# Quantile aggregation over dilated graph neighbour lists, with layer norm and MLP

A Trainium2 kernel in Tile, and a series of changes to it. Each change is traced through the code, then its result is given.

`list_path` runs generator streams under a planner, `Plan`, which keeps a clock per engine and at each turn resumes the stream with the earliest start, ties going to the lower rank. A `Job` gathers neighbour rows into `A` by indirect DMA, adds `HUGE` to removed rows, and sorts each list with vector min and max operations between `A` and `other`, which lies in PSUM for short lists and in SBUF for long ones. The sorted entries are multiplied by quantile weights `w`, summed and transposed by matmuls into `pt`, passed through a two-layer MLP and scattered to the output rows. Tile inserts the semaphores and assigns slots. For many tiles that stay live across yields, a `users` count, `free` and `room` keep the planned order within the slots of its tag.

## The inputs

The reference program's inputs, by name, type and shape:

~~~text
x: float32 [16, 1024, 64]
adj: float32 [16, 1024, 1024]
nodemask: bool [16, 1024]
L1_gnn_W1: float32 [64, 128]
L1_gnn_b1: float32 [128]
L1_gnn_W2: float32 [128, 64]
L1_gnn_b2: float32 [64]
~~~

## The kernel

This version passes the check below. Parts that the changes do not touch are left out, as marked.

~~~python
import math
from contextlib import ExitStack
from types import SimpleNamespace
import concourse.bass as bass
import concourse.tile as tile
from concourse import mybir
from concourse._compat import with_exitstack
F32 = mybir.dt.float32
BF = mybir.dt.bfloat16
HF = mybir.dt.float16
I32 = mybir.dt.int32
U8 = mybir.dt.uint8
AF = mybir.ActivationFunctionType
OP = mybir.AluOpType
AX = mybir.AxisListType
P = 128
EPS = 1e-5
T_THRESH = 10.0
FAR = 8192.0
BIG = 2048.0
HUGE = 1.0e30
QUANTILES = ((0.25, 0.25), (0.75, 0.25), (0.5, 0.5))
GB = 4
SUB = 32
NSEG = 4
STEPS = (16, 20, 24, 32)
CLS = 15 + len(STEPS) + 1
CAPS = (
    [0, 15, 10, 8, 7, 7, 6] + [5] * 4 + [4] * 4 + [3] * 6 + [2] * 6 + [1] * 5
)
LONG = (88, 31, 24, 20)
LSEG = 8
LCAPS = (24, 16, 16, 16)
LSUB = 8
MOST = 8
# ... lines 36 to 50 left out
SHORT = {
# ... lines 52 to 60 left out
}
def runs_of(left):
    left, runs = sorted(left), []
    while left:
        best = left[:1]
        for s in sorted({x - left[0] for x in left[1:]}):
            run = left[:1]
            while run[-1] + s in left:
                run.append(run[-1] + s)
            if len(run) > len(best):
                best = run
        runs.append((best[0], best[1] - best[0] if len(best) > 1 else 1, len(best), 1, 1))
        left = [x for x in left if x not in best]
    return runs
def grids_of(left):
# ... lines 76 to 97 left out
    return grids
def numbers(run):
    first, d1, n1, d2, n2 = run
    return [first + d2 * k2 + d1 * k1 for k2 in range(n2) for k1 in range(n1)]
GOES = {
# ... lines 103 to 113 left out
GOES_LONG = {
# ... lines 115 to 119 left out
def network(n, width):
# ... lines 121 to 131 left out
    for layer in reversed(layers):
        kinds, after = {}, {}
        rule = dict(zip(sorted({(at[i], at[j]) for i, j, _, _ in layer}), next(rules, "")))
        for i, j, lo, hi in layer:
# ... lines 136 to 141 left out
            for turn, (op, x, copy) in enumerate(results):
                kinds.setdefault((turn, op == OP.max, ai, aj, j - i, copy), []).append(i)
                after[x] = copy
        for x, copy in after.items():
            at[x] = copy
        for (_, is_max, *kind), left in sorted(kinds.items()):
            cover = grids_of if rule else runs_of
            ops.extend((OP.max if is_max else OP.min, *kind, run) for run in cover(left))
    return spread(ops, width), count, at
def spread(ops, width):
    left, order = list(ops), []
    clock, ready = 0.0, {}
    while left:
        best, reads, writes = None, set(), set()
        for k, (op, ai, aj, dist, copy, run) in enumerate(left):
            run = numbers(run)
            near = {(ai, i) for i in run} | {(aj, i + dist) for i in run}
            out = {(copy, i + (dist if op == OP.max else 0)) for i in run}
            if not (near & writes or out & (reads | writes)):
                begin = max(clock, *(ready.get(key, 0.0) for key in near))
                if best is None or begin < best[0]:
                    best = begin, k, out
            reads |= near
            writes |= out
        begin, k, out = best
        clock = begin + 0.07 + len(numbers(left[k][5])) * width * 1.04e-3
        ready.update((key, clock + 0.15) for key in out)
        order.append(left.pop(k))
    return order
INF = float("inf")
BREATH = 0.8
AHEAD = 16
SLACK = 2.0
LOOSE = 7.0
class Timed:
    def __init__(self, plan, name, engine):
        self._plan, self._name, self._engine = plan, name, engine
    def __getattr__(self, op):
        def call(*args, **kwargs):
            ins = getattr(self._engine, op)(*args, **kwargs)
            self._plan.note(self._name, op, args, kwargs)
            return ins
        return call
class Plan:
    def __init__(self, nc):
        names = {"vector": "DVE", "scalar": "ACT", "tensor": "PE", "gpsimd": "POOL", "sync": "SP"}
        self.nc = SimpleNamespace(
            **{attr: Timed(self, name, getattr(nc, attr)) for attr, name in names.items()}
        )
        self.clock = dict.fromkeys([*names.values(), "DMA"], 0.0)
        self.ready, self.used, self.users = {}, {}, {}
        self.slots, self.streams = {}, []
        self.last = self.own = None
    def tile(self, pool, shape, dtype, name, bufs, users=0):
        res = pool.tile(shape, dtype, name=name, bufs=bufs)
        self.slots.setdefault(name, []).append(res.tensor.name)
        self.users[res.tensor.name] = users
        return res
    def release(self, tile_):
        self.users[tile_.tensor.name] -= 1
    def room(self, name, bufs):
        tiles = self.slots.get(name, ())
        if len(tiles) < bufs:
            return 0.0
        old = tiles[-bufs]
        return INF if self.users[old] else max(self.used.get(old, 0.0), self.ready.get(old, 0.0))
    def at(self, *tiles):
        return max(self.ready.get(t.tensor.name, INF) for t in tiles)
    def note(self, engine, op, args, kwargs):
# ... lines 211 to 246 left out
        return start
    def add(self, stream, rank):
        need = next(stream, None)
        if need is not None:
            self.streams.append([need, rank, stream])
    def run(self, done=lambda: False):
        while self.streams and not done():
            def begin(entry):
                (engine, when, *own), rank, _ = entry
                rank = rank() if callable(rank) else rank
                return max(self.clock[engine], when()), own[0](rank) if own else rank
            entry = min(self.streams, key=begin)
            assert begin(entry)[0] < INF, "streams wait for one another"
            entry[0] = next(entry[2], None)
            if entry[0] is None:
                self.streams.remove(entry)
# ... lines 263 to 274 left out
):
    nc = tc.nc
    B = x.shape[0]
    flags = ctx.enter_context(tc.tile_pool(name="flags", bufs=1))
    go = flags.tile([P, 1], I32, name="go")
# ... lines 280 to 286 left out
def list_path(ctx, tc, x, adj, nodemask, w1, b1, w2, b2, out, go):
    nc = tc.nc
    B, N, C = x.shape
    H = w1.shape[1]
    CO = w2.shape[1]
    NT = N // P
    HALF = 512
    BPH = HALF // P
    NG = B // GB
    TS = N + 1
    W = C + 2
    PW = W // 2
    REC = 8 * NSEG + 2
    X1 = W
    R0 = X1 + C
    RW = R0 + REC
    NTAU = N // SUB
    NF = NG + NG + len(LONG)
    consts = ctx.enter_context(tc.tile_pool(name="consts", bufs=1))
    dram = ctx.enter_context(tc.tile_pool(name="dram", bufs=1, space=bass.MemoryType.DRAM))
    grp = ctx.enter_context(tc.tile_pool(name="grp", bufs=2))
    gat = ctx.enter_context(tc.tile_pool(name="gat", bufs=3))
    tiny = ctx.enter_context(tc.tile_pool(name="tiny", bufs=2))
    mlp = ctx.enter_context(tc.tile_pool(name="mlp", bufs=2))
    ps_t = ctx.enter_context(tc.tile_pool(name="ps_t", bufs=2, space=bass.MemoryType.PSUM))
    ps_s = ctx.enter_context(tc.tile_pool(name="ps_s", bufs=3, space=bass.MemoryType.PSUM))
    ps_o = ctx.enter_context(tc.tile_pool(name="ps_o", bufs=1, space=bass.MemoryType.PSUM))
    diff = consts.tile([P, P], I32, name="diff")
    nc.gpsimd.iota(diff, pattern=[[1, P]], base=0, channel_multiplier=-1)
    ident = consts.tile([P, P], F32, name="ident")
    nc.vector.tensor_scalar(ident, diff, 0.0, None, op0=OP.is_equal)
    off_diag = consts.tile([P, P], HF, name="off_diag")
    nc.vector.tensor_scalar(off_diag, diff, 0.0, None, op0=OP.not_equal)
    earlier = consts.tile([P, P], BF, name="earlier")
    nc.vector.tensor_scalar(earlier, diff, 0.0, None, op0=OP.is_gt)
    ones = consts.tile([P, P], BF, name="ones")
    nc.vector.memset(ones, 1.0)
    ones_f = consts.tile([P, P], F32, name="ones_f")
    nc.vector.memset(ones_f, 1.0)
    col = grp.tile([P, N], I32, name="gat_rows", bufs=1)
    nc.gpsimd.iota(col, pattern=[[1, N]], base=0, channel_multiplier=0)
    col_f = consts.tile([P, N], F32, name="col_f")
    nc.vector.tensor_copy(col_f, col)
    zero = consts.tile([P, 1], BF, name="zero")
    nc.vector.memset(zero, 0.0)
    zeros = zero.to_broadcast([P, N])
    place1 = consts.tile([P, P], F32, name="place1")
    nc.vector.tensor_scalar(place1, col[:, :P], 1.0, None, op0=OP.add)
    cls_i = grp.tile([P, N], I32, name="gat_rows", bufs=1)[:, :CLS * NT]
    cls_i = cls_i.rearrange("p (c t) -> p c t", t=NT)
    nc.gpsimd.iota(cls_i, pattern=[[-1, CLS], [0, NT]], base=CLS - 1, channel_multiplier=0)
    cls = consts.tile([P, CLS, NT], F32, name="cls")
    nc.vector.tensor_copy(cls, cls_i)
    row_i = consts.tile([P, NT], I32, name="row_i")
    nc.gpsimd.iota(row_i, pattern=[[P, NT]], base=0, channel_multiplier=1)
    row_f = consts.tile([P, NT], F32, name="row_f")
    nc.vector.tensor_copy(row_f, row_i)
    part = consts.tile([P, 1], I32, name="part")
    nc.gpsimd.iota(part, pattern=[[0, 1]], base=0, channel_multiplier=1)
    which = consts.tile([P, 2], I32, name="which")
    nc.vector.tensor_scalar(which[:, 1:2], part, 3, None, op0=OP.logical_shift_right)
    nc.vector.tensor_scalar(which[:, 0:1], which[:, 1:2], GB - 1, None, op0=OP.bitwise_and)
    toff = consts.tile([P, 2], F32, name="toff")
    nc.vector.tensor_scalar(toff, which, float(TS), None, op0=OP.mult)
    noff = consts.tile([P, 2], F32, name="noff")
    nc.vector.tensor_scalar(noff, which, float(N), None, op0=OP.mult)
    caps = consts.tile([P, NTAU], F32, name="caps")
    for t, cap in enumerate(CAPS):
        nc.vector.memset(caps[:, t:t + 1], float(cap if t else N))
    w1_sb = consts.tile([2 * C, H], F32, name="w1_sb")
    nc.sync.dma_start(w1_sb[:C, :], w1)
    nc.sync.dma_start(w1_sb[C:, :], w1)
    w2_sb = consts.tile([H, CO], F32, name="w2_sb")
    nc.sync.dma_start(w2_sb, w2)
    b1_sb = consts.tile([H, 1], F32, name="b1_sb")
    nc.sync.dma_start(b1_sb, b1.rearrange("(h o) -> h o", o=1))
    b2_sb = consts.tile([1, 4 * CO], F32, name="b2_sb")
    for k in range(4):
        nc.sync.dma_start(b2_sb[:, k * CO:(k + 1) * CO], b2.rearrange("(o c) -> o c", o=1))
    taus = consts.tile([P, len(QUANTILES)], F32, name="taus")
    for k, (tau, wt) in enumerate(QUANTILES):
        nc.vector.memset(taus[:, k:k + 1], tau)
    wt0 = consts.tile([P, 1], F32, name="wt0")
    nc.vector.memset(wt0, QUANTILES[0][1])
    before = consts.tile([P, NT], F32, name="before")
    nc.vector.tensor_scalar(before, col_f[:, :NT], -float(P), None, op0=OP.mult)
    idle = consts.tile([P, 1], F32, name="idle")
    turn = consts.tile([P, 1], F32, name="turn")
    ovf = consts.tile([P, NF], F32, name="ovf")
    nc.vector.memset(ovf, 0.0)
    tab = dram.tile([B * TS, W], F32, name="tab")
    srt = [dram.tile([GB * N, RW], F32, name=f"srt{g}") for g in range(NG)]
    none = consts.tile([B, W], F32, name="none")
# ... lines 380 to 416 left out
    def dilation(m, mask, T):
        skip = tiny.tile([P, 2, T], F32, name="skip")
        half = tiny.tile([P, T], I32, name="half")
        nc.vector.tensor_scalar(half, m, 1.0, None, op0=OP.add)
        nc.vector.tensor_scalar(half, half, 1, None, op0=OP.logical_shift_right)
        far = tiny.tile([P, T], F32, name="far")
        nc.vector.tensor_scalar(far, m, T_THRESH, None, op0=OP.is_gt)
        nc.vector.tensor_tensor(far, far, mask, OP.mult)
        nc.vector.tensor_scalar(far, far, -FAR, FAR, op0=OP.mult, op1=OP.add)
        nc.vector.tensor_tensor(skip[:, 0, :], far, half, OP.add)
        nc.vector.tensor_scalar(skip[:, 1, :], skip[:, 0, :], 2.0, None, op0=OP.mult)
        return skip
    def index_of(dst, src, scale, offset):
        nc.vector.tensor_scalar(dst, src, scale, offset, op0=OP.mult, op1=OP.add)
    batch = [
# ... lines 432 to 434 left out
    def known(st, *names):
        return max(at(st[name]) if name in st else INF for name in names)
    def loads(pool, now):
        def nodes(st, b):
            yield "SP", lambda: room("xt", 3)
            st["xt"] = new(pool, [P, NT, C], F32, "xt", 3, users=1)
            nc.sync.dma_start(st["xt"], x[b].rearrange("(t p) c -> p t c", p=P))
            st["mrow"] = new(tiny, [NT, P], U8, "mrow", 3)
            nc.sync.dma_start(st["mrow"], nodemask[b].rearrange("(t p) -> t p", p=P))
# ... lines 444 to 487 left out
    def listing(pool, now):
# ... lines 489 to 498 left out
        for b, st in enumerate(batch):
            now[0] = b
            for t in range(NT):
# ... lines 502 to 513 left out
                st["listed"] += 1
    def turned(st, hf, k, h2, pt):
        yield "ACT", lambda: at(pt)
        nc.scalar.copy(
            st["att"][hf][:, h2 * BPH:(h2 + 1) * BPH, k * P:(k + 1) * P],
            pt.rearrange("p (q i) -> p q i", i=P),
        )
        free(pt)
        st["copied"][hf] += 1
# ... lines 523 to 584 left out
    def channels(pool, now):
        for b, st in enumerate(batch):
            now[0] = b
            row = lambda: st["row"]
            yield "DVE", lambda: known(st, "row") if st["residual"] == 2 else INF
            yield from normed(row()[:, :, :C], row()[:, :, X1:R0])
            nc.sync.dma_start(
                tab[b * TS:b * TS + N, :].rearrange("(t p) w -> p t w", p=P), row()[:, :, :W]
            )
            st["normed"] = True
    def endings(pool, now):
        first = lambda rank: rank - 3000
        for b, st in enumerate(batch):
# ... lines 598 to 626 left out
            K = CLS * NT
# ... lines 628 to 653 left out
            progress["batches"] = b + 1
    def gather(dst, src, idx):
        nc.gpsimd.indirect_dma_start(
            out=dst, out_offset=None, in_=src,
            in_offset=bass.IndirectOffsetOnAxis(ap=idx, axis=0),
        )
    def scatter(dst, src, idx, others):
        if plan.last is others:
            nc.gpsimd.memset(turn, 0.0)
        ins = nc.gpsimd.indirect_dma_start(
            out=dst, out_offset=bass.IndirectOffsetOnAxis(ap=idx, axis=0),
            in_=src, in_offset=None,
        )
        for other in others:
            tc.declare_no_dep(ins.ins, other, reason="rows of their own")
        others.append(ins.ins)
        plan.last = others
    class Job:
        def __init__(self, pool, n, T, keys, idx, node, mask, nodes_i, table, S, g, name="places",
                     bufs=4, rank=0):
            self.__dict__.update(locals())
            self.short = pool is gat
        def run(self):
            n, T, pool, short = self.n, self.T, self.pool, self.short
            since = []
            own = () if short else (lambda rank: self.rank,)
            pace = lambda: since[0] + 1.3 * len(since) if not short else 0.0
            yield "POOL", lambda: max(
                at(self.idx), room(self.name, self.bufs), room("S", 4) if short else 0.0
            ), *own
            A = self.A = new(pool, [P, n, T, W], F32, self.name, self.bufs, users=1)
            progress["ahead"] += T * (n - 1)
            if short:
                mine = self.S
                self.S = new(pool, [P, T, C], F32, "S", 4, users=1)
                nc.sync.dma_start(self.S, mine[:, :, :C])
                self.residual = mine[:, :, X1:R0]
            for t in range(T):
                for k in range(n - 1):
                    if t or k:
                        yield "POOL", pace, *own
                    since.append(since[0] if since else plan.clock["POOL"])
                    gather(A[:, k + 1, t, :], self.table, self.idx[:, t, k:k + 1])
                    progress["ahead"] -= 1
            yield "DVE", lambda: max(
                at(A, self.S) + SLACK, room("prod", 2) if short else 0.0,
                room("other" if short else "long_other", 1),
            ), self.later
            yield from self.sort()
        def later(self, rank):
            return rank - 900 if progress["ahead"] < AHEAD else rank + 2000
        def urgent(self):
            return -1000 if progress["ahead"] < AHEAD else 5000
        def sort(self):
            n, T, pool, short, A, S = self.n, self.T, self.pool, self.short, self.A, self.S
            name = "" if short else "l"
            bufs = 2 if short else 1
            rem = new(pool, [P, n - 1, T, 2], F32, name + "rem2", bufs)
            nc.vector.tensor_tensor(
                rem, A[:, 1:, :, C:],
                self.node.unsqueeze(1).unsqueeze(3).to_broadcast([P, n - 1, T, 2]), OP.is_equal,
            )
            gone = new(pool, [P, n - 1, T], F32, name + "gone", bufs)
            nc.vector.tensor_tensor(gone, rem[:, :, :, 0], rem[:, :, :, 1], OP.max)
            ok = new(pool, [P, n - 1, T], F32, name + "ok", bufs)
            nc.vector.scalar_tensor_tensor(
                ok, self.keys.rearrange("p t k -> p k t"), 0.0, gone, op0=OP.is_gt,
                op1=OP.subtract,
            )
            valid = new(pool, [P, T], F32, name + "valid", bufs)
            nc.vector.tensor_reduce(valid, ok.rearrange("p k t -> p t k"), AX.X, OP.add)
            ops, count, copies = network(n, T * C)
            K = len(QUANTILES)
            q = new(pool, [P, K, T], F32, name + "q", bufs)
            nc.vector.tensor_tensor(
                q, taus.unsqueeze(2).to_broadcast([P, K, T]),
                valid.unsqueeze(1).to_broadcast([P, K, T]), OP.mult,
            )
            u = new(pool, [P, K, count, T], F32, name + "wu", 1)
            nc.vector.tensor_tensor(
                u, col_f[:, :count].unsqueeze(1).unsqueeze(3).to_broadcast([P, K, count, T]),
                q.unsqueeze(2).to_broadcast([P, K, count, T]), OP.subtract,
            )
            vals = A[:, 1:, :, :].rearrange("p k t w -> p (k t) w")[:, :, :C]
            nc.vector.scalar_tensor_tensor(
                vals,
                gone.rearrange("p k t -> p (k t)").unsqueeze(2).to_broadcast([P, (n - 1) * T, C]),
                HUGE, vals, op0=OP.mult, op1=OP.add,
            )
            if short:
                Bt = new(ps_o, [P, 3 * HALF], F32, "other", 1, users=1)
                other = Bt[:, :n * T * C].rearrange("p (k t c) -> p k t c", k=n, t=T)
            else:
                other = Bt = new(pool, [P, n, T, C], F32, "long_other", 1, users=1)
            yield "ACT", lambda: at(u) + SLACK
            nc.scalar.activation(u, u, AF.Abs)
            nc.scalar.activation(u, u, AF.Relu, bias=wt0, scale=-QUANTILES[0][1])
            def places(copy, run, shift=0):
                first, d1, n1, d2, n2 = run
                first += shift
                if copy == 2:
                    return S[:, :, :C].unsqueeze(1)
                src = A if copy == 0 else other
                if n2 == 1:
                    return src[:, first:first + d1 * (n1 - 1) + 1:d1, :, :C]
                one = src[:, first, 0, :C]
                row = src.shape[3]
                return bass.AP(
                    tensor=one.tensor, offset=one.offset,
                    ap=[one.ap[0], [d2 * row, n2], [d1 * row, n1], one.ap[1]],
                )
            done, since = {}, 0.0
            begin = plan.clock["DVE"]
            for op, ai, aj, dist, copy, run in ops:
                each = numbers(run)
                near = [(ai, i) for i in each] + [(aj, i + dist) for i in each]
                soon = max(done.get(key, begin) for key in near)
                yield "DVE", lambda: soon, self.later
                a = places(ai, run)
                c = places(aj, run, dist)
                shift = dist if op == OP.max else 0
                dst = places(copy, run, shift)
                plan.own = soon
                nc.vector.tensor_tensor(dst, a, c, op)
                plan.own = None
                done.update(((copy, i + shift), plan.clock["DVE"] + 0.15) for i in each)
                if not short:
                    since += 0.07 + len(each) * T * C * 1.04e-3
                    if since > BREATH:
                        nc.vector.memset(idle, 0.0)
                        since = 0.0
            yield "DVE", lambda: at(u) + SLACK, self.later
            w = new(pool, [P, count, T], F32, name + "w", bufs)
            nc.vector.tensor_tensor(w, u[:, 0, :, :], u[:, 1, :, :], OP.add)
            nc.vector.scalar_tensor_tensor(w, u[:, 2, :, :], 2.0, w, op0=OP.mult, op1=OP.add)
            total = max(count + 1, 4)
            prod = None
            if short:
                prod = new(pool, [P, T, total, C], F32, "prod", 2, users=1)
                if count + 1 < total:
                    nc.vector.memset(prod[:, :, count + 1:, :], 0.0)
            for copy in range(2):
                for run in runs_of([k for k in range(count) if copies[k] == copy]):
                    first, step, number = run[:3]
                    sl = slice(first, first + step * (number - 1) + 1, step)
                    src = places(copy, run)
                    nc.vector.tensor_tensor(
                        prod[:, :, sl, :].rearrange("p t k c -> p k t c") if short else src, src,
                        w[:, sl, :].unsqueeze(3).to_broadcast([P, number, T, C]), OP.mult,
                    )
            if short:
                free(A)
                free(Bt)
                yield "ACT", lambda: at(S)
                nc.scalar.copy(prod[:, :, count, :], S[:, :, :C])
                free(S)
                terms = [
                    [prod[:, t, k:min(k + 2, total), :].rearrange("p k c -> p (k c)")
                     for k in (0, *range(4, total, 2), 2)]
                    for t in range(T)
                ]
                plan.add(self.layers(terms, [prod]), self.urgent)
            else:
                terms = [[places(copies[k], (k, 1, 1, 1, 1))[:, 0, 0, :] for k in range(count)]
                         + [S[:, 0, :C]]]
                plan.add(self.layers(terms, [A, Bt]), -1000)
        def layers(self, terms, sources):
            T, R = self.T, terms[0][0].shape[1]
            yield "PE", lambda: max(at(*sources) + LOOSE, room("y", 5), room("pt", 2))
            y = new(mlp, [P, T, CO], F32, "y", 5, users=1)
            x1 = y
            if self.short:
                nc.sync.dma_start(x1, self.residual)
            else:
                x1 = self.S[:, :, X1:R0]
            for t0 in range(0, T, 4):
                ts = range(t0, min(t0 + 4, T))
                M = len(ts) * P
                if t0:
                    yield "PE", lambda: room("pt", 2)
                pt = new(ps_t, [P, HALF], F32, "pt", 2, users=1)
                for i, t in enumerate(ts):
                    for k, term in enumerate(terms[t]):
                        nc.tensor.matmul(
                            pt[:term.shape[1], i * P:(i + 1) * P], term, ident,
                            start=(k == 0), stop=(k == len(terms[t]) - 1),
                        )
                if t0 + 4 >= T:
                    for tile_ in sources:
                        free(tile_)
                yield "ACT", lambda: max(at(pt) + SLACK, room("ot", 2))
                ot = new(mlp, [2 * C, HALF], F32, "ot", 2)
                nc.scalar.copy(ot[:R, :M], pt[:R, :M])
                free(pt)
                yield "PE", lambda: max(at(ot) + SLACK, room("ps_small", 3))
                ph = new(ps_s, [P, HALF], F32, "ps_small", 3, users=1)
                nc.tensor.matmul(ph[:, :M], w1_sb[:R, :], ot[:R, :M], start=True, stop=True)
                yield "ACT", lambda: max(at(ph) + SLACK, room("hid", 2))
                hid = new(mlp, [H, HALF], F32, "hid", 2)
                nc.scalar.activation(hid[:, :M], ph[:, :M], AF.Relu, bias=b1_sb)
                free(ph)
                yield "PE", lambda: max(at(hid) + SLACK, room("ps_small", 3))
                py = new(ps_s, [P, HALF], F32, "ps_small", 3, users=1)
                pv = py[:, :len(ts) * CO].rearrange("p (t c) -> p t c", c=CO)
                nc.tensor.matmul(
                    py[:, :len(ts) * CO], ones_f[:1, :], b2_sb[:, :len(ts) * CO],
                    start=True, stop=False,
                )
                for i, t in enumerate(ts):
                    nc.tensor.matmul(
                        pv[:, i, :], hid[:, i * P:(i + 1) * P], w2_sb, start=False,
                        stop=(i == len(ts) - 1),
                    )
                yield "DVE", lambda: at(py) + LOOSE
                for i, t in enumerate(ts):
                    nc.vector.scalar_tensor_tensor(
                        y[:, t, :], pv[:, i, :], self.mask[:, t:t + 1], x1[:, t, :],
                        op0=OP.mult, op1=OP.add,
                    )
                free(py)
            for t in range(T):
                yield "POOL", lambda: at(y) + LOOSE
                scatter(out_rows, y[:, t, :], self.nodes_i[:, t:t + 1], scatters)
            free(y)
            progress["jobs"][self.g] += 1
    def group(g):
        yield "SP", lambda: 0.0 if progress["batches"] >= (g + 1) * GB and (
            g < 2 or progress["jobs"][g - 2] == len(set(CAPS[1:]))
        ) else INF
        R = (g + 1) * GB
        table = tab[:R * TS, :]
        recs = new(grp, [P, NTAU, REC], F32, "recs", 2)
        tiles = srt[g].rearrange("(t p) w -> p t w", p=P)
        nc.sync.dma_start(recs, tiles[:, :, R0:])
        yield "DVE", lambda: at(recs)
        lists = recs[:, :, :8 * NSEG]
        node = recs[:, :, REC - 2]
        mask = recs[:, :, REC - 1]
        nodes = new(grp, [P, NTAU], F32, "nodes", 1)
        nc.vector.tensor_scalar(
            nodes, node, noff[:, 0:1], float(g * GB * N), op0=OP.add, op1=OP.add
        )
        nodes_i = new(grp, [P, NTAU], I32, "nodes_i", 2)
        nc.vector.tensor_copy(nodes_i, nodes)
        yield "POOL", lambda: at(nodes_i)
        full = new(grp, [P, N], F32, "gat_rows", 1)
        gather(full, adj_rows, nodes_i[:, 0:1])
        yield "DVE", always
        found = new(grp, [P, NTAU, 8 * NSEG], BF, "gfound", 1)
        nc.vector.tensor_scalar(found, lists, 0.0, None, op0=OP.is_gt)
        m = tiny.tile([P, NTAU], F32, name="gm")
        nc.vector.tensor_reduce(m, found, AX.X, OP.add)
        over = tiny.tile([P, NTAU], F32, name="over")
        nc.vector.tensor_reduce(
            over, found.rearrange("p t (s e) -> p t s e", e=8)[:, :, :, 7], AX.X, OP.max
        )
        nc.vector.memset(over[:, 0:1], 0.0)
        big = tiny.tile([P, NTAU], F32, name="big")
# ... lines 912 to 914 left out
        base = tiny.tile([P, 1], F32, name="gbase")
        nc.vector.tensor_scalar(base, toff[:, 0:1], float(g * GB * TS), None, op0=OP.add)
        basep = tiny.tile([P, 1], F32, name="gbasep")
        nc.vector.tensor_scalar(basep, base, float(PW), float(C // 2), op0=OP.mult, op1=OP.add)
        based = tiny.tile([P, 1], F32, name="gbased")
        nc.vector.tensor_scalar(based, base, float(N), None, op0=OP.add)
        drop = new(tiny, [P, 2, 2], F32, "drop", 2)
        keys = new(grp, [P, NTAU, 16], F32, "keys", 2)
        nc.vector.memset(keys, 0.0)
        left = tiny.tile([P, 8 * NSEG], F32, name="left")
        for t in range(1, NTAU):
            nc.vector.max(out=keys[:, t, :8], in_=lists[:, t, :])
            if CAPS[t] > 8:
# ... lines 928 to 932 left out
            if t % 8 == 0:
                yield "DVE", always
        assert all(cap <= T_THRESH for cap in CAPS[2:])
        skip = dilation(m[:, 1:2], mask[:, 1:2], 1)
        hit = tiny.tile([P, 2, 16], F32, name="hit")
# ... lines 938 to 949 left out
        index_of(didx, node[:, 0:2], float(PW), basep)
        idx = new(grp, [P, NTAU, 16], I32, "idx", 2)
        index_of(idx, keys, -1.0, based)
        yield "DVE", lambda: at(full)
        nc.vector.scalar_tensor_tensor(
            full, col_f, node[:, 0:1], full, op0=OP.not_equal, op1=OP.mult
        )
        nb = new(grp, [P, N], BF, "nb", 1)
        nc.vector.tensor_scalar(nb, full, 0.0, None, op0=OP.is_gt)
        cum = full
        nc.vector.tensor_tensor_scan(cum, nb, zeros, 0.0, op0=OP.add, op1=OP.add)
        skip = dilation(cum[:, N - 1:N], mask[:, 0:1], 1)
        for e in range(2):
            nc.vector.tensor_scalar(
                nb, cum, skip[:, e, :], None, op0=OP.is_lt, op1=OP.add,
                accum_out=drop[:, 0, e:e + 1],
            )
        yield "POOL", lambda: at(drop)
        for e in range(2):
            nc.gpsimd.indirect_dma_start(
# ... lines 970 to 973 left out
        classes = []
        for t in range(1, NTAU):
            if classes and CAPS[t] == CAPS[classes[-1][0]]:
                classes[-1].append(t)
            else:
                classes.append([t])
        for i, ts in enumerate(classes):
            n, T = CAPS[ts[0]] + 1, len(ts)
            sl = slice(ts[0], ts[-1] + 1)
# ... lines 983 to 985 left out
            )
            plan.add(job.run(), 100 * g + i)
        progress["groups"] = g + 1
    def long_lists(pool):
# ... lines 990 to 992 left out
        for l, K in enumerate(LONG):
            n = K + 1
            yield "SP", always
            S = new(pool, [P, 1, RW], F32, "lS", 4)
# ... lines 997 to 1004 left out
            nodes = tiny.tile([P, 1], F32, name="lnodes")
# ... lines 1006 to 1051 left out
            m = tiny.tile([P, 1], F32, name="lm")
# ... lines 1053 to 1059 left out
            based = tiny.tile([P, 1], F32, name="lbased")
# ... lines 1061 to 1072 left out
    with tc.tile_pool(name="lay0", bufs=2) as pool:
# ... lines 1074 to 1080 left out
    with tc.tile_pool(name="long", bufs=1) as pool:
# ... lines 1082 to 1084 left out
    bad = tiny.tile([P, 1], F32, name="bad")
    nc.vector.tensor_reduce(bad, ovf, AX.X, OP.max)
    pf = ps_s.tile([P, HALF], F32, name="ps_small")
# ... lines 1088 to 1090 left out
def dense_path(ctx, tc, b, x, adj, nodemask, w1, b1, w2, b2, out):
    nc = tc.nc
    B, N, C = x.shape
    H = w1.shape[1]
    CO = w2.shape[1]
    NT = N // P
    HALF = 512
    NH = N // HALF
    BPH = HALF // P
    def of(t):
        return t[bass.ds(b, 1)].squeeze(0)
    consts = ctx.enter_context(tc.tile_pool(name="d_consts", bufs=1))
    state = ctx.enter_context(tc.tile_pool(name="d_state", bufs=1))
    once = ctx.enter_context(tc.tile_pool(name="d_once", bufs=1))
    rows = ctx.enter_context(tc.tile_pool(name="d_rows", bufs=2))
    small = ctx.enter_context(tc.tile_pool(name="d_small", bufs=2))
    work = ctx.enter_context(tc.tile_pool(name="d_work", bufs=2))
    dram = ctx.enter_context(tc.tile_pool(name="d_dram", bufs=1, space=bass.MemoryType.DRAM))
    ps_e = ctx.enter_context(tc.tile_pool(name="d_ps_e", bufs=3, space=bass.MemoryType.PSUM))
    ps_t = ctx.enter_context(tc.tile_pool(name="d_ps_t", bufs=2, space=bass.MemoryType.PSUM))
    diff = consts.tile([P, P], I32, name="diff")
    nc.gpsimd.iota(diff, pattern=[[1, P]], base=0, channel_multiplier=-1)
    ident = consts.tile([P, P], F32, name="ident")
    nc.vector.tensor_scalar(ident, diff, 0.0, None, op0=OP.is_equal)
    ident_b = consts.tile([P, P], BF, name="ident_b")
    nc.vector.tensor_scalar(ident_b, diff, 0.0, None, op0=OP.is_equal)
    off_diag = consts.tile([P, P], BF, name="off_diag")
    nc.vector.tensor_scalar(off_diag, diff, 0.0, None, op0=OP.not_equal)
    before = consts.tile([P, P], BF, name="before")
    nc.vector.tensor_scalar(before, diff, 0.0, None, op0=OP.is_gt)
    zeros = consts.tile([P, N], BF, name="zeros")
    nc.vector.memset(zeros, 0.0)
    w1_sb = consts.tile([C, H], F32, name="w1_sb")
    nc.sync.dma_start(w1_sb, w1)
    w2_sb = consts.tile([H, CO], F32, name="w2_sb")
    nc.sync.dma_start(w2_sb, w2)
    b1_sb = consts.tile([H, 1], F32, name="b1_sb")
    nc.sync.dma_start(b1_sb, b1.rearrange("(h o) -> h o", o=1))
    b2_sb = consts.tile([P, CO], F32, name="b2_sb")
    nc.sync.dma_start(b2_sb, bass.AP(tensor=b2.tensor, offset=b2.offset, ap=[[0, P], [1, CO]]))
    def normed(h, xt):
        s = small.tile([P, NT], F32, name="ln_s")
        nc.vector.tensor_reduce(s, xt, AX.X, OP.add)
        nc.vector.tensor_scalar(s, s, 1.0 / C, None, op0=OP.mult)
        xc = once.tile([P, NT, C], F32, name="ln_xc")
        nc.vector.tensor_tensor(xc, xt, s.unsqueeze(2).to_broadcast([P, NT, C]), OP.subtract)
        sq = once.tile([P, NT, C], F32, name="ln_sq")
        nc.vector.tensor_tensor(sq, xc, xc, OP.mult)
        v = small.tile([P, NT], F32, name="ln_v")
# ... lines 1140 to 1146 left out
    def transposed(src):
        res = once.tile([C, N], F32, name="chan_rows")
        for hf in range(NH):
            pt = ps_t.tile([P, HALF], F32, name="pt")
            for k in range(BPH):
                nc.tensor.transpose(pt[:C, k * P:(k + 1) * P], src[:, hf * BPH + k, :], ident)
            nc.scalar.copy(res[:, hf * HALF:(hf + 1) * HALF], pt[:C, :])
        return res
    xt = state.tile([P, NT, C], F32, name="xt")
    nc.sync.dma_start(xt, of(x).rearrange("(t p) c -> p t c", p=P))
    mrow = small.tile([NT, P], U8, name="mrow")
    nc.sync.dma_start(mrow, of(nodemask).rearrange("(t p) -> t p", p=P))
    mrow_f = small.tile([NT, P], F32, name="mrow_f")
    nc.vector.tensor_copy(mrow_f, mrow)
    pm = ps_t.tile([P, HALF], F32, name="pt")
    nc.tensor.transpose(pm[:, :NT], mrow_f, ident[:NT, :NT])
    mask = state.tile([P, NT], F32, name="mask")
    nc.vector.tensor_copy(mask, pm[:, :NT])
    h0 = once.tile([P, NT, C + 1], F32, name="h0")
    nc.vector.memset(h0[:, :, C:], 1.0)
    normed(h0[:, :, :C], xt)
    nv = state.tile([P, NT, N], BF, name="nv")
    vt = state.tile([P, NT, N], BF, name="vt")
    removed = once.tile([P, NT, N], BF, name="removed")
    for t in range(NT):
        blk = slice(t * P, (t + 1) * P)
        at = rows.tile([P, N], F32, name="at")
        nc.sync.dma_start(at, of(adj)[blk, :])
        att = rows.tile([P, NT, P], F32, name="att")
        for hf in range(NH):
            pt = ps_t.tile([P, HALF], F32, name="pt")
# ... lines 1178 to 1183 left out
        pm = ps_t.tile([P, HALF], F32, name="pt")
# ... lines 1185 to 1188 left out
        deg = small.tile([P, 1], F32, name="deg")
# ... lines 1190 to 1199 left out
        cum = rows.tile([P, N], F32, name="cum", bufs=1)
        nc.vector.tensor_tensor_scan(cum, nb, zeros, 0.0, op0=OP.add, op1=OP.add)
        m = cum[:, N - 1:N]
        skip = small.tile([P, 2], F32, name="skip")
        half = small.tile([P, 1], I32, name="half")
        nc.vector.tensor_scalar(half, m, 1.0, None, op0=OP.add)
        nc.vector.tensor_scalar(half, half, 1, None, op0=OP.logical_shift_right)
        far = small.tile([P, 1], F32, name="far")
# ... lines 1208 to 1213 left out
        hit = rows.tile([P, N], BF, name="hit")
# ... lines 1215 to 1219 left out
    pos = small.tile([P, NT], F32, name="pos")
    for t in range(NT):
        blk = slice(t * P, (t + 1) * P)
        pr = ps_t.tile([P, N], BF, name="pt")
        for q in range(NT):
            nc.tensor.transpose(pr[:, q * P:(q + 1) * P], removed[:, q, blk], ident_b)
        rem = rows.tile([P, N], BF, name="hit")
# ... lines 1227 to 1239 left out
    npos = state.tile([P, len(QUANTILES), NT], F32, name="npos")
    for k, (tau, wt) in enumerate(QUANTILES):
        nc.vector.tensor_scalar(npos[:, k, :], pos, -tau * wt, None, op0=OP.mult)
    h1 = state.tile([P, NT, C], F32, name="h1")
    normed(h1, xt)
    ht = transposed(h1)
    ht_d = dram.tile([C, N], F32, name="ht_d")
    nc.sync.dma_start(ht_d, ht)
    agg = state.tile([P, NT, C], F32, name="agg")
    for c in range(C):
        hrow = work.tile([P, N], F32, name="hrow", bufs=3)
        nc.sync.dma_start(hrow, ht_d[c:c + 1, :].to_broadcast([P, N]))
        order = work.tile([P, NT, N], BF, name="order")
        for q in range(NT):
# ... lines 1254 to 1257 left out
            tie = work.tile([P, P], BF, name="tie")
# ... lines 1259 to 1266 left out
        for t in range(NT):
            blk = slice(t * P, (t + 1) * P)
            e = ps_e.tile([P, N], F32, name="e")
# ... lines 1270 to 1278 left out
            u = work.tile([P, len(QUANTILES), N], BF, name="u", bufs=3)
# ... lines 1280 to 1287 left out
            wsum = work.tile([P, N], BF, name="wsum")
            nc.vector.tensor_tensor(wsum, u[:, 0, :], u[:, 1, :], OP.add)
            nc.vector.tensor_tensor(wsum, wsum, u[:, 2, :], OP.add)
            prod = work.tile([P, N], BF, name="prod", bufs=1)
# ... lines 1292 to 1296 left out
    hid = once.tile([H, N], F32, name="hid")
    for hf in range(NH):
        col = slice(hf * HALF, (hf + 1) * HALF)
        ph = ps_t.tile([P, HALF], F32, name="pt")
        nc.tensor.matmul(ph, w1_sb, ot[:, col], start=True, stop=True)
        nc.scalar.activation(hid[:, col], ph, AF.Relu, bias=b1_sb)
    py = ps_t.tile([P, NT, CO], F32, name="pt")
# ... lines 1304 to 1307 left out
    y = once.tile([P, NT, CO], F32, name="y")
# ... lines 1309 to 1312 left out
_INS = ["x", "adj", "nodemask", "L1_gnn_W1", "L1_gnn_b1", "L1_gnn_W2", "L1_gnn_b2"]
def kernel(**inputs):
# ... lines 1315 to 1321 left out
    for name in _INS:
# ... lines 1323 to 1326 left out
        args.append(nc.dram_tensor(f"in_{name}_dram", a.shape, _mybir.dt.from_np(a.dtype), kind="ExternalInput").ap())
    args.append(nc.dram_tensor("out_0_dram", inputs["x"].shape, F32, kind="ExternalOutput").ap())
# ... lines 1329 to 1333 left out
~~~

## The check

Each version is built for the chip and then run in the instruction-level simulator with its race detector on. The run must end, and the outputs must be finite and agree with the reference within bounds. A version can fail by a data race (a PSUM bank conflict among them), a semaphore race, a deadlock, NaN or inf, wrong values, a read of memory that it has not written, or a refusal by the build. The simulator fills memory that was never written with NaN and refuses most reads of bytes that still belong to an earlier tile. Tile gives a tile its slot at its first write; tiles of one tag take their slots in the order in which the code first writes them, while other ready work may be reordered; a deadlock over slots is found when the kernel is built.

## Change 1, to the kernel above

~~~diff
--- before.py
+++ after.py
@@ -792,8 +792,22 @@
                 prod = new(pool, [P, T, total, C], F32, "prod", 2, users=1)
                 if count + 1 < total:
                     nc.vector.memset(prod[:, :, count + 1:, :], 0.0)
-            for copy in range(2):
-                for run in runs_of([k for k in range(count) if copies[k] == copy]):
+            helped = plan.clock["ACT"] < plan.clock["DVE"] + 2.0
+            for copy in (1, 0):
+                mine = [k for k in range(count) if copies[k] == copy]
+                if helped and (copy == 0 or not short):
+                    yield "ACT", lambda: at(w) + SLACK
+                    for e, k in enumerate(mine):
+                        if e and e % 4 == 0:
+                            yield "ACT", always
+                        for t in range(T):
+                            src = places(copy, (k, 1, 1, 1, 1))[:, 0, t, :]
+                            nc.scalar.activation(
+                                prod[:, t, k, :] if short else src, src, AF.Copy,
+                                scale=w[:, k, t:t + 1],
+                            )
+                    continue
+                for run in runs_of(mine):
                     first, step, number = run[:3]
                     sl = slice(first, first + step * (number - 1) + 1, step)
                     src = places(copy, run)
@@ -804,7 +818,8 @@
             if short:
                 free(A)
                 free(Bt)
-                yield "ACT", lambda: at(S)
+                if not helped:
+                    yield "ACT", lambda: at(S)
                 nc.scalar.copy(prod[:, :, count, :], S[:, :, :C])
                 free(S)
                 terms = [
~~~

The change multiplies the sorted values by `w` on the scalar engine, entry by entry with new yields, whenever the planned scalar clock is early enough. Two things are to be checked: whether `w`, `prod` and `other` keep their slots until the last scalar access that follows those yields, and whether the per-`k`, per-`t` activations write the same elements as the vector products they replace.

`other` is made with `users=1` in a tag of one slot, and the gate before `sort` holds `room("other" if short else "long_other", 1)`, which is `INF` while that count stands. No yield lies between this gate and the line making `Bt`, so a single short job stands between there and `free(Bt)`. The new yields fall inside that stretch, and every read of `w`, `A` and `Bt` is issued above `free(A)` and `free(Bt)`. `prod` carries its own count for its two slots. A long job keeps `long_other` until `layers` has issued its matmuls, which covers its one `lw` slot.

`places(copy, (k, 1, 1, 1, 1))[:, 0, t, :]` is entry `k` of list `t`, C values per partition. The factor `w[:, k, t:t + 1]` is one value per partition, and the output is `prod[:, t, k, :]`, or `src` itself for a long list, as in the vector form. Each `k` has one `copies[k]`, so the order `(1, 0)` visits it once. A short job's copy 1 still falls through to `runs_of(mine)`. The same elements are written.

Verdict: it passes the check.

Result: the version passed the check.

## Change 2, on top of change 1

~~~diff
--- before.py
+++ after.py
@@ -173,6 +173,7 @@
 AHEAD = 16
 SLACK = 2.0
 LOOSE = 7.0
+LATE = 14.0
 class Timed:
     def __init__(self, plan, name, engine):
         self._plan, self._name, self._engine = plan, name, engine
@@ -695,13 +696,12 @@
                     since.append(since[0] if since else plan.clock["POOL"])
                     gather(A[:, k + 1, t, :], self.table, self.idx[:, t, k:k + 1])
                     progress["ahead"] -= 1
-            yield "DVE", lambda: max(
-                at(A, self.S) + SLACK, room("prod", 2) if short else 0.0,
-                room("other" if short else "long_other", 1),
-            ), self.later
+            yield "DVE", lambda: at(A, self.S) + SLACK, self.soon
             yield from self.sort()
         def later(self, rank):
             return rank - 900 if progress["ahead"] < AHEAD else rank + 2000
+        def soon(self, rank):
+            return rank - (950 if progress["ahead"] < AHEAD else -1900)
         def urgent(self):
             return -1000 if progress["ahead"] < AHEAD else 5000
         def sort(self):
@@ -729,25 +729,42 @@
                 q, taus.unsqueeze(2).to_broadcast([P, K, T]),
                 valid.unsqueeze(1).to_broadcast([P, K, T]), OP.mult,
             )
-            u = new(pool, [P, K, count, T], F32, name + "wu", 1)
+            u = new(pool, [P, K, count, T], F32, name + "wu", bufs)
             nc.vector.tensor_tensor(
                 u, col_f[:, :count].unsqueeze(1).unsqueeze(3).to_broadcast([P, K, count, T]),
                 q.unsqueeze(2).to_broadcast([P, K, count, T]), OP.subtract,
             )
-            vals = A[:, 1:, :, :].rearrange("p k t w -> p (k t) w")[:, :, :C]
-            nc.vector.scalar_tensor_tensor(
-                vals,
-                gone.rearrange("p k t -> p (k t)").unsqueeze(2).to_broadcast([P, (n - 1) * T, C]),
-                HUGE, vals, op0=OP.mult, op1=OP.add,
-            )
+            helped = plan.clock["ACT"] < plan.clock["DVE"] + 2.0
+            if helped:
+                yield "ACT", lambda: at(gone) + SLACK
+                nc.scalar.mul(gone, gone, HUGE)
+                for t in range(T):
+                    for k in range(1, n):
+                        if (t or k > 1) and k % 4 == 1:
+                            yield "ACT", always
+                        val = A[:, k, t, :C]
+                        nc.scalar.activation(val, val, AF.Identity, bias=gone[:, k - 1, t:t + 1])
+            else:
+                vals = A[:, 1:, :, :].rearrange("p k t w -> p (k t) w")[:, :, :C]
+                nc.vector.scalar_tensor_tensor(
+                    vals,
+                    gone.rearrange("p k t -> p (k t)").unsqueeze(2).to_broadcast(
+                        [P, (n - 1) * T, C]
+                    ),
+                    HUGE, vals, op0=OP.mult, op1=OP.add,
+                )
+            yield "ACT", lambda: at(u) + SLACK
+            nc.scalar.activation(u, u, AF.Abs)
+            nc.scalar.activation(u, u, AF.Relu, bias=wt0, scale=-QUANTILES[0][1])
+            yield "DVE", lambda: max(
+                at(A) + SLACK if helped else 0.0, room("prod", 2) if short else 0.0,
+                room("other" if short else "long_other", 1),
+            ), self.later
             if short:
                 Bt = new(ps_o, [P, 3 * HALF], F32, "other", 1, users=1)
                 other = Bt[:, :n * T * C].rearrange("p (k t c) -> p k t c", k=n, t=T)
             else:
                 other = Bt = new(pool, [P, n, T, C], F32, "long_other", 1, users=1)
-            yield "ACT", lambda: at(u) + SLACK
-            nc.scalar.activation(u, u, AF.Abs)
-            nc.scalar.activation(u, u, AF.Relu, bias=wt0, scale=-QUANTILES[0][1])
             def places(copy, run, shift=0):
                 first, d1, n1, d2, n2 = run
                 first += shift
@@ -834,8 +851,8 @@
                 plan.add(self.layers(terms, [A, Bt]), -1000)
         def layers(self, terms, sources):
             T, R = self.T, terms[0][0].shape[1]
-            yield "PE", lambda: max(at(*sources) + LOOSE, room("y", 5), room("pt", 2))
-            y = new(mlp, [P, T, CO], F32, "y", 5, users=1)
+            yield "PE", lambda: max(at(*sources) + LOOSE, room("y", 6), room("pt", 2))
+            y = new(mlp, [P, T, CO], F32, "y", 6, users=1)
             x1 = y
             if self.short:
                 nc.sync.dma_start(x1, self.residual)
@@ -879,7 +896,7 @@
                         pv[:, i, :], hid[:, i * P:(i + 1) * P], w2_sb, start=False,
                         stop=(i == len(ts) - 1),
                     )
-                yield "DVE", lambda: at(py) + LOOSE
+                yield "DVE", lambda: at(py) + LATE
                 for i, t in enumerate(ts):
                     nc.vector.scalar_tensor_tensor(
                         y[:, t, :], pv[:, i, :], self.mask[:, t:t + 1], x1[:, t, :],
@@ -887,7 +904,7 @@
                     )
                 free(py)
             for t in range(T):
-                yield "POOL", lambda: at(y) + LOOSE
+                yield "POOL", lambda: at(y) + LATE
                 scatter(out_rows, y[:, t, :], self.nodes_i[:, t:t + 1], scatters)
             free(y)
             progress["jobs"][self.g] += 1
@@ -914,7 +931,7 @@
         full = new(grp, [P, N], F32, "gat_rows", 1)
         gather(full, adj_rows, nodes_i[:, 0:1])
         yield "DVE", always
-        found = new(grp, [P, NTAU, 8 * NSEG], BF, "gfound", 1)
+        found = new(grp, [P, N], BF, "gfound", 1).rearrange("p (t e) -> p t e", t=NTAU)
         nc.vector.tensor_scalar(found, lists, 0.0, None, op0=OP.is_gt)
         m = tiny.tile([P, NTAU], F32, name="gm")
         nc.vector.tensor_reduce(m, found, AX.X, OP.add)
@@ -969,7 +986,7 @@
         nc.vector.scalar_tensor_tensor(
             full, col_f, node[:, 0:1], full, op0=OP.not_equal, op1=OP.mult
         )
-        nb = new(grp, [P, N], BF, "nb", 1)
+        nb = new(grp, [P, N], BF, "gfound", 1)
         nc.vector.tensor_scalar(nb, full, 0.0, None, op0=OP.is_gt)
         cum = full
         nc.vector.tensor_tensor_scan(cum, nb, zeros, 0.0, op0=OP.add, op1=OP.add)
~~~

The change starts the front of `sort` before `other` has room, can move the `HUGE` addition to the scalar engine, and puts `found` and `nb` under one tag. Two things are to be checked: whether every `gone` and `wu` tile has its last reader issued before a later job's tile takes its slot, and whether `found` is fully read before `nb` is written in `gfound`.

`u` is made as `new(pool, [P, K, count, T], F32, name + "wu", bufs)` with no `users`, and the gate reads only `at(A, self.S) + SLACK`. For a long job `bufs` is 1. The last reader of `lwu` forms `w`, behind the second gate and the whole network, so long job Y can write its `lwu` while job X still owes that read.

`lw`, also one slot, is first written in the order of the second gate, and nothing ties that to the front's order. X with 88 rows on ACT takes 22 turns; Y with `helped` false adds `HUGE` in one vector instruction and can pass first. Y's `w` then needs Y's `u`, Y's `u` needs X's `lwu` slot, and X's `w`, which releases it, must follow Y's in `lw`. The circle is closed. Short jobs behind Y's write of `lwu` fill four `S` and six `y` slots.

`gone` lacks a count too, but its readers precede the second gate and need nothing of Y. `found` is read by both reductions before `nb` is written, so `gfound` holds.

Verdict: it deadlocks.

Result: the version deadlocked.

~~~text
DeadlockException: Deadlock detected!
Tile S_11700 (needed by I-11701, InstDMACopy from kernel.py::182) is waiting for a slot of tag 'S' (without tag= or offset=, a tile's tag is its name) of pool 'gat' (bufs=4); all of that tag's slots are held by S_11208, S_11349, S_11526, S_9890.
Tile y_12551 (needed by I-12552, InstDMACopy from kernel.py::182) is waiting for a slot of tag 'y' (without tag= or offset=, a tile's tag is its name) of pool 'mlp' (bufs=6); all of that tag's slots are held by y_11390, y_11610, y_11826, y_11947, y_12103, y_12414.
Tile lwu_10934 (needed by I-10935, InstTensorTensor from kernel.py::182) is waiting for a slot of tag 'lwu' (without tag= or offset=, a tile's tag is its name) of pool 'long' (bufs=1); all of that tag's slots are held by lwu_10624.
[cut]
~~~

## Change 3, on top of change 1

~~~diff
--- before.py
+++ after.py
@@ -173,6 +173,7 @@
 AHEAD = 16
 SLACK = 2.0
 LOOSE = 7.0
+LATE = 14.0
 class Timed:
     def __init__(self, plan, name, engine):
         self._plan, self._name, self._engine = plan, name, engine
@@ -696,12 +697,14 @@
                     gather(A[:, k + 1, t, :], self.table, self.idx[:, t, k:k + 1])
                     progress["ahead"] -= 1
             yield "DVE", lambda: max(
-                at(A, self.S) + SLACK, room("prod", 2) if short else 0.0,
-                room("other" if short else "long_other", 1),
-            ), self.later
+                at(A, self.S) + SLACK,
+                *(room(("" if short else "l") + name, 2 if short else 1) for name in ("gone", "wu")),
+            ), self.soon
             yield from self.sort()
         def later(self, rank):
             return rank - 900 if progress["ahead"] < AHEAD else rank + 2000
+        def soon(self, rank):
+            return rank - (950 if progress["ahead"] < AHEAD else -1900)
         def urgent(self):
             return -1000 if progress["ahead"] < AHEAD else 5000
         def sort(self):
@@ -713,7 +716,7 @@
                 rem, A[:, 1:, :, C:],
                 self.node.unsqueeze(1).unsqueeze(3).to_broadcast([P, n - 1, T, 2]), OP.is_equal,
             )
-            gone = new(pool, [P, n - 1, T], F32, name + "gone", bufs)
+            gone = new(pool, [P, n - 1, T], F32, name + "gone", bufs, users=1)
             nc.vector.tensor_tensor(gone, rem[:, :, :, 0], rem[:, :, :, 1], OP.max)
             ok = new(pool, [P, n - 1, T], F32, name + "ok", bufs)
             nc.vector.scalar_tensor_tensor(
@@ -729,25 +732,43 @@
                 q, taus.unsqueeze(2).to_broadcast([P, K, T]),
                 valid.unsqueeze(1).to_broadcast([P, K, T]), OP.mult,
             )
-            u = new(pool, [P, K, count, T], F32, name + "wu", 1)
+            u = new(pool, [P, K, count, T], F32, name + "wu", bufs, users=1)
             nc.vector.tensor_tensor(
                 u, col_f[:, :count].unsqueeze(1).unsqueeze(3).to_broadcast([P, K, count, T]),
                 q.unsqueeze(2).to_broadcast([P, K, count, T]), OP.subtract,
             )
-            vals = A[:, 1:, :, :].rearrange("p k t w -> p (k t) w")[:, :, :C]
-            nc.vector.scalar_tensor_tensor(
-                vals,
-                gone.rearrange("p k t -> p (k t)").unsqueeze(2).to_broadcast([P, (n - 1) * T, C]),
-                HUGE, vals, op0=OP.mult, op1=OP.add,
-            )
+            helped = progress["batches"] == B
+            if helped:
+                yield "ACT", lambda: at(gone) + SLACK
+                nc.scalar.mul(gone, gone, HUGE)
+                for t in range(T):
+                    for k in range(1, n):
+                        if (t or k > 1) and k % 4 == 1:
+                            yield "ACT", always
+                        val = A[:, k, t, :C]
+                        nc.scalar.activation(val, val, AF.Identity, bias=gone[:, k - 1, t:t + 1])
+            else:
+                vals = A[:, 1:, :, :].rearrange("p k t w -> p (k t) w")[:, :, :C]
+                nc.vector.scalar_tensor_tensor(
+                    vals,
+                    gone.rearrange("p k t -> p (k t)").unsqueeze(2).to_broadcast(
+                        [P, (n - 1) * T, C]
+                    ),
+                    HUGE, vals, op0=OP.mult, op1=OP.add,
+                )
+            free(gone)
+            yield "ACT", lambda: at(u) + SLACK
+            nc.scalar.activation(u, u, AF.Abs)
+            nc.scalar.activation(u, u, AF.Relu, bias=wt0, scale=-QUANTILES[0][1])
+            yield "DVE", lambda: max(
+                at(A) + SLACK if helped else 0.0, room("prod", 2) if short else 0.0,
+                room("other" if short else "long_other", 1),
+            ), self.later
             if short:
                 Bt = new(ps_o, [P, 3 * HALF], F32, "other", 1, users=1)
                 other = Bt[:, :n * T * C].rearrange("p (k t c) -> p k t c", k=n, t=T)
             else:
                 other = Bt = new(pool, [P, n, T, C], F32, "long_other", 1, users=1)
-            yield "ACT", lambda: at(u) + SLACK
-            nc.scalar.activation(u, u, AF.Abs)
-            nc.scalar.activation(u, u, AF.Relu, bias=wt0, scale=-QUANTILES[0][1])
             def places(copy, run, shift=0):
                 first, d1, n1, d2, n2 = run
                 first += shift
@@ -786,13 +807,14 @@
             w = new(pool, [P, count, T], F32, name + "w", bufs)
             nc.vector.tensor_tensor(w, u[:, 0, :, :], u[:, 1, :, :], OP.add)
             nc.vector.scalar_tensor_tensor(w, u[:, 2, :, :], 2.0, w, op0=OP.mult, op1=OP.add)
+            free(u)
             total = max(count + 1, 4)
             prod = None
             if short:
                 prod = new(pool, [P, T, total, C], F32, "prod", 2, users=1)
                 if count + 1 < total:
                     nc.vector.memset(prod[:, :, count + 1:, :], 0.0)
-            helped = plan.clock["ACT"] < plan.clock["DVE"] + 2.0
+            helped = progress["batches"] == B
             for copy in (1, 0):
                 mine = [k for k in range(count) if copies[k] == copy]
                 if helped and (copy == 0 or not short):
@@ -834,8 +856,8 @@
                 plan.add(self.layers(terms, [A, Bt]), -1000)
         def layers(self, terms, sources):
             T, R = self.T, terms[0][0].shape[1]
-            yield "PE", lambda: max(at(*sources) + LOOSE, room("y", 5), room("pt", 2))
-            y = new(mlp, [P, T, CO], F32, "y", 5, users=1)
+            yield "PE", lambda: max(at(*sources) + LOOSE, room("y", 6), room("pt", 2))
+            y = new(mlp, [P, T, CO], F32, "y", 6, users=1)
             x1 = y
             if self.short:
                 nc.sync.dma_start(x1, self.residual)
@@ -914,7 +936,7 @@
         full = new(grp, [P, N], F32, "gat_rows", 1)
         gather(full, adj_rows, nodes_i[:, 0:1])
         yield "DVE", always
-        found = new(grp, [P, NTAU, 8 * NSEG], BF, "gfound", 1)
+        found = new(grp, [P, N], BF, "gfound", 1).rearrange("p (t e) -> p t e", t=NTAU)
         nc.vector.tensor_scalar(found, lists, 0.0, None, op0=OP.is_gt)
         m = tiny.tile([P, NTAU], F32, name="gm")
         nc.vector.tensor_reduce(m, found, AX.X, OP.add)
@@ -969,7 +991,7 @@
         nc.vector.scalar_tensor_tensor(
             full, col_f, node[:, 0:1], full, op0=OP.not_equal, op1=OP.mult
         )
-        nb = new(grp, [P, N], BF, "nb", 1)
+        nb = new(grp, [P, N], BF, "gfound", 1)
         nc.vector.tensor_scalar(nb, full, 0.0, None, op0=OP.is_gt)
         cum = full
         nc.vector.tensor_tensor_scan(cum, nb, zeros, 0.0, op0=OP.add, op1=OP.add)
~~~

The change starts the front of `sort` earlier behind room tests on `gone` and `wu`, can move the `HUGE` addition to the scalar engine, and puts `found` and `nb` under one tag. Two things are to be checked: whether `found` has its last reader issued before `nb` takes the `gfound` slot, and whether the counts on `gone` and `wu` cover every reader until `free`.

`found` is a `[P, N]` tile viewed with `t=NTAU`. N / NTAU is `SUB`, 32, which equals 8 * `NSEG`, so the view has the earlier shape. The reductions into `m` and `over` stand right below its write with no yield between. `nb` is first written after `at(full)`, and its scan and both `accum_out` passes follow without a yield. Each `gfound` tile thus has its printed accesses in one unbroken stretch, and one slot serves.

`gone` and `u` carry `users=1`, and the gate tests two slots for a short job and one for a long, matching `bufs`. `room` is `INF` until the tile that many places back is released, and no yield lies between this gate and the write of `u`. `free(gone)` stands below both branches, after `nc.scalar.mul` and all n − 1 activations per list, or after the vector addition. `free(u)` stands below the second line of `w`, its last reader. `other` and `prod` are tested at the second gate, directly above `Bt`. In code order each slot of these tags is fully read before it is taken again.

Verdict: it passes the check.

Result: the version passed the check.

## Change 4, on top of change 3

~~~diff
--- before.py
+++ after.py
@@ -737,7 +737,7 @@
                 u, col_f[:, :count].unsqueeze(1).unsqueeze(3).to_broadcast([P, K, count, T]),
                 q.unsqueeze(2).to_broadcast([P, K, count, T]), OP.subtract,
             )
-            helped = progress["batches"] == B
+            helped = plan.clock["ACT"] < plan.clock["DVE"] + 2.0
             if helped:
                 yield "ACT", lambda: at(gone) + SLACK
                 nc.scalar.mul(gone, gone, HUGE)
@@ -814,22 +814,8 @@
                 prod = new(pool, [P, T, total, C], F32, "prod", 2, users=1)
                 if count + 1 < total:
                     nc.vector.memset(prod[:, :, count + 1:, :], 0.0)
-            helped = progress["batches"] == B
-            for copy in (1, 0):
-                mine = [k for k in range(count) if copies[k] == copy]
-                if helped and (copy == 0 or not short):
-                    yield "ACT", lambda: at(w) + SLACK
-                    for e, k in enumerate(mine):
-                        if e and e % 4 == 0:
-                            yield "ACT", always
-                        for t in range(T):
-                            src = places(copy, (k, 1, 1, 1, 1))[:, 0, t, :]
-                            nc.scalar.activation(
-                                prod[:, t, k, :] if short else src, src, AF.Copy,
-                                scale=w[:, k, t:t + 1],
-                            )
-                    continue
-                for run in runs_of(mine):
+            for copy in range(2):
+                for run in runs_of([k for k in range(count) if copies[k] == copy]):
                     first, step, number = run[:3]
                     sl = slice(first, first + step * (number - 1) + 1, step)
                     src = places(copy, run)
@@ -840,8 +826,7 @@
             if short:
                 free(A)
                 free(Bt)
-                if not helped:
-                    yield "ACT", lambda: at(S)
+                yield "ACT", lambda: at(S)
                 nc.scalar.copy(prod[:, :, count, :], S[:, :, :C])
                 free(S)
                 terms = [
@@ -901,7 +886,7 @@
                         pv[:, i, :], hid[:, i * P:(i + 1) * P], w2_sb, start=False,
                         stop=(i == len(ts) - 1),
                     )
-                yield "DVE", lambda: at(py) + LOOSE
+                yield "DVE", lambda: at(py) + LATE
                 for i, t in enumerate(ts):
                     nc.vector.scalar_tensor_tensor(
                         y[:, t, :], pv[:, i, :], self.mask[:, t:t + 1], x1[:, t, :],
@@ -909,7 +894,7 @@
                     )
                 free(py)
             for t in range(T):
-                yield "POOL", lambda: at(y) + LOOSE
+                yield "POOL", lambda: at(y) + LATE
                 scatter(out_rows, y[:, t, :], self.nodes_i[:, t:t + 1], scatters)
             free(y)
             progress["jobs"][self.g] += 1
~~~

The change picks the engine for the `HUGE` addition from planned clocks, returns the `w` products to the vector engine, and uses `LATE` for two waits. Two things are to be checked: whether the room tests on `gone` and `wu` hold for every job that suspends inside `sort`, and whether the vector products cover every `k` below `count` before `A` and `Bt` are freed.

The gate before `sort` keeps `for name in ("gone", "wu")`, two slots for a short job and one for a long. Nothing yields from there to the write of `u`, so the test and both first writes are one step of the planner. A job may then suspend in the `helped` branch, at `at(u)`, at the second gate or in the network; the count of `gone` stays at 1 through the branch, and that of `u` through all of these. `free(gone)` comes after whichever branch `helped` picked, and `free(u)` after `w`. A third short job therefore meets `INF` until the `gone` and `u` two places back are released. `LATE` moves only planned starts; `free(py)` and `free(y)` still follow the last access.

`runs_of` loops until `left` is empty and removes only what each run holds, so the runs for copies 0 and 1 cover each such `k` below `count` once. Each run of a short job writes `prod[:, :, sl, :]` from `places(copy, run)` and `w[:, sl, :]` with the same first, step and number. These reads are issued above `free(A)` and `free(Bt)`. Column `count` comes from `S`, whose own `free(S)` follows the copy, and the `memset` fills the rest. `prod` is complete.

Verdict: it passes the check.

Result: the version passed the check.
